# A change to a kernel

A Trainium2 kernel in raw Bass. Each change is traced through the code before it is run; then its result is given, and at the end why.

## The inputs

From the reference program:

~~~python
kernel_name = 'mk_seq_postln_d1_jaxref_r4_b59cee'
_drawn_inputs = setup_inputs
def setup_inputs(seed: int=0):
    np.random.seed(seed)
    _w = jnp.asarray
    def _L0_attn_setup():
        import jax, jax.numpy as jnp
        import numpy as np
        IN_FEATURES = 512
        HEAD_NUM = 64
        D = IN_FEATURES // HEAD_NUM
        SCALE = float(np.sqrt(D))
        key = jax.random.key(seed)
        ks = jax.random.split(key, 9)
        F = IN_FEATURES
        x = jax.random.normal(ks[0], (4, 256, F), dtype=jnp.float32)
        w = lambda k: jax.random.normal(k, (F, F), dtype=jnp.float32) * 0.02
        b = lambda k: jax.random.normal(k, (F,), dtype=jnp.float32) * 0.01
        return {'x': x, 'Wq': w(ks[1]), 'bq': b(ks[2]), 'Wk': w(ks[3]), 'bk': b(ks[4]), 'Wv': w(ks[5]), 'bv': b(ks[6]), 'Wo': w(ks[7]), 'bo': b(ks[8])}
    _L0_attn_in = _L0_attn_setup()
    def _L0_ffn_setup():
        import jax, jax.numpy as jnp
        import numpy as np
        TOPK = 6
        CAP = 256
        ROUTE_SCALE = 1.0
        key = jax.random.key(seed)
        k = jax.random.split(key, 6)
        B, T, C = (2, 512, 512)
        E, H, HS = (64, 64, 128)
        std = 0.01
        return {'x': jax.random.normal(k[0], (B, T, C), jnp.float32), 'w_gate': jax.random.normal(k[1], (C, E), jnp.float32) * std, 'w_shared_up': jax.random.normal(k[2], (C, 2 * HS), jnp.float32) * std, 'w_shared_down': jax.random.normal(k[3], (HS, C), jnp.float32) * std, 'w_up': jax.random.normal(k[4], (E, C, 2 * H), jnp.float32) * std, 'w_down': jax.random.normal(k[5], (E, H, C), jnp.float32) * std}
    _L0_ffn_in = _L0_ffn_setup()
    _d = {'L0_attn_x': _L0_attn_in['x'], 'L0_attn_Wq': _L0_attn_in['Wq'], 'L0_attn_bq': _L0_attn_in['bq'], 'L0_attn_Wk': _L0_attn_in['Wk'], 'L0_attn_bk': _L0_attn_in['bk'], 'L0_attn_Wv': _L0_attn_in['Wv'], 'L0_attn_bv': _L0_attn_in['bv'], 'L0_attn_Wo': _L0_attn_in['Wo'], 'L0_attn_bo': _L0_attn_in['bo'], 'L0_ffn_w_gate': _L0_ffn_in['w_gate'], 'L0_ffn_w_shared_up': _L0_ffn_in['w_shared_up'], 'L0_ffn_w_shared_down': _L0_ffn_in['w_shared_down'], 'L0_ffn_w_up': _L0_ffn_in['w_up'], 'L0_ffn_w_down': _L0_ffn_in['w_down']}
    _x0 = _d['L0_attn_x']
    _d['L0_attn_x'] = jax.random.normal(jax.random.fold_in(jax.random.key(seed), 1), (1, 2048, 512), dtype=_x0.dtype)
    del _x0
    return _d
def setup_inputs(seed=0):
    import zlib
    import numpy as np
    out = dict(_drawn_inputs(seed))
    spreads = {}
    factors = {'L0_attn_Wq': 8.0,
     'L0_attn_bq': 8.0,
     'L0_attn_Wk': 8.0,
     'L0_attn_bk': 8.0,
     'L0_attn_Wv': 7.693,
     'L0_attn_bv': 8.0,
     'L0_attn_Wo': 6.288,
     'L0_attn_bo': 5.907,
     'L0_ffn_w_gate': 8.0,
     'L0_ffn_w_shared_up': 8.0,
     'L0_ffn_w_shared_down': 8.0,
     'L0_ffn_w_up': 8.0,
     'L0_ffn_w_down': 8.0}
    for name, (base, spread) in spreads.items():
        noise = np.random.default_rng([zlib.crc32(name.encode()), seed]).standard_normal(out[name].shape)
        drawn = base * np.exp(spread * noise) if base else spread * noise
        out[name] = jnp.asarray(drawn.astype(out[name].dtype))
    for name, factor in factors.items():
        out[name] = (out[name] * factor).astype(out[name].dtype)
    return out
~~~

## The kernel

This version passes the check below. Parts that the changes do not touch are left out, as marked.

~~~python
from contextlib import ExitStack
from itertools import zip_longest
import numpy as np
import concourse.bass as bass
from concourse import mybir
F32 = mybir.dt.float32
F32R = mybir.dt.float32r
BF16 = mybir.dt.bfloat16
U32 = mybir.dt.uint32
ALU = mybir.AluOpType
ACT = mybir.ActivationFunctionType
AX = mybir.AxisListType
P = 128
BANK = 512
class Counter:
    def __init__(self, handle):
        self.handle, self.count = handle, 0
    def add(self, n):
        self.count += n
        return (self, self.count)
class Queue:
    def __init__(self):
        self.ops, self.seen = [], {}
    def wait(self, *marks):
        for mark in marks:
            if mark is None:
                continue
            counter, value = mark
            if self.seen.get(id(counter), 0) < value:
                self.seen[id(counter)] = value
                self.ops.append(lambda e, h=counter.handle, v=value: e.wait_ge(h, v))
    def do(self, op, counter=None, by=1):
        if counter is None:
            self.ops.append(op)
            return None
        self.ops.append(lambda e, h=counter.handle: op(e).then_inc(h, by))
        return counter.add(by)
    def run(self, e):
        for op in self.ops:
            op(e)
def build(nc, x, Wq, bq, Wk, bk, Wv, bv, Wo, bo, w_gate, w_sup, w_sdown, w_up, w_down, out):
    _, T, C = x.shape
    D = 64
    H = C // D
    SCALE = float(np.sqrt(8.0))
    E = w_gate.shape[1]
    HE = w_down.shape[1]
    HS = w_sdown.shape[0]
    TOPK, CAP, EPS = 6, 256, 1e-5
    KC = C // P
    NT = T // P
    QC = 256
    QT = QC // P
    NCH = T // QC
    HALF = T // 2
    KT4 = T // P // 4
    SKIP = 1 << 17
    ctx = ExitStack()
    with ctx:
        def sb(name, shape, dt=F32, stack=ctx):
            return stack.enter_context(nc.sbuf_tensor(name, shape, dt))
        def counter(name):
            return Counter(ctx.enter_context(nc.semaphore(name)))
        def hbm(name, shape, dt=F32):
            return nc.dram_tensor(name, shape, dt).ap()
# ... lines 66 to 69 left out
        slots = [ctx.enter_context(nc.psum_tensor(f"slot{i}", [P, 2 * BANK], F32)) for i in range(3)]
        pv_acc = ctx.enter_context(nc.psum_tensor("pv_acc", [P, BANK], F32))
        misc = ctx.enter_context(nc.psum_tensor("misc", [P, BANK], F32))
        slot_free = [[], [], []]
        slot_turn = [0]
        def take_slot():
            i = slot_turn[0] % 3
            slot_turn[0] += 1
            return i, slots[i]
        ident = sb("ident", [P, P])
        slot_of = sb("slot_of", [P, NT, TOPK], U32)
        weight_of = sb("weight_of", [P, NT, TOPK])
        half_neg = sb("half_neg", [P, 1])
        att = ExitStack()
        rows_first = ExitStack()
        stage = [sb(f"stage{i}", [P, 2, C], F32, rows_first) for i in range(4)]
        stage_gap = sb("stage_gap", [P, 4, T], F32, rows_first)
        stage += [sb(f"stage{i}", [P, 2, C], F32, rows_first) for i in range(4, NT // 2)]
        rows_first.close()
        k_stack = sb("k_stack", [P, H, T], F32R, att)
        early = ExitStack()
        raw_k = ExitStack()
        w_raw = [sb("w_raw0", [P, KC, C], F32, raw_k)]
        raw_k.close()
        q_hi = [sb("q_hi0", [P, 2 * BANK], F32R, early)]
        q_lo = [sb("q_lo0", [P, 2 * BANK], F32R, early)]
        w_raw += [sb(f"w_raw{i}", [P, KC, C], F32, early) for i in (1, 2)]
        q_hi.append(sb("q_hi1", [P, 2 * BANK], F32R, early))
        q_lo.append(sb("q_lo1", [P, 2 * BANK], F32R, early))
        x_lo = sb("x_lo", [P, NT, KC, P], F32R, early)
        early.close()
        v_pair = sb("v_pair", [P, NT, H, P], F32R, att)
        wo_sb = sb("wo_sb", [P, KC, C], F32, att)
        wg_sb = sb("wg_sb", [P, KC, E], F32, att)
        bo_all = sb("bo_all", [P, C], F32, att)
        before = sb("before", [P, P], BF16, att)
        ones_bf = sb("ones_bf", [P, P], BF16, att)
        iota_e = sb("iota_e", [P, E], F32, att)
        count_so_far = sb("count_so_far", [P, E], BF16, att)
        pro = ExitStack()
        x_hi = sb("x_hi", [P, NT, KC, P], F32R, pro)
        w_hi, w_lo = [None] * 2, [None] * 2
        w_hi[0], w_lo[0] = (sb(name, [P, KC, C], F32R, pro) for name in ("w_hi0", "w_lo0"))
        v_rows = ExitStack()
        bv_all = sb("bv_all", [P, C], F32, v_rows)
        v_gap = sb("v_gap", [P, C], F32, v_rows)
        v_plain = [sb(f"v_plain{i}", [P, 2, C], F32, v_rows) for i in range(2)]
        v_rows.close()
        w_hi[1], w_lo[1] = (sb(name, [P, KC, C], F32R, pro) for name in ("w_hi1", "w_lo1"))
        zeros = sb("zeros", [P, C // 2], F32, pro)
        bias_k = sb("bias_k", [P, KC], F32, pro)
        bias_q = sb("bias_q", [P, KC], F32, pro)
        pro.close()
        prob = sb("prob", [P, 2, QT, T], F32, att)
        p_hi = [sb(f"p_hi{i}", [P, 4, QC], F32R, att) for i in range(2)]
        p_lo = [sb(f"p_lo{i}", [P, 4, QC], F32R, att) for i in range(2)]
        q_stack = [sb(f"q_stack{i}", [P, 2, QC], F32R, att) for i in range(2)]
        row_min = sb("row_min", [P, 2, QT, 2], F32, att)
        row_sum = sb("row_sum", [P, 2, QT, 2], F32, att)
        row_inv = sb("row_inv", [P, QT], F32, att)
        scaled = sb("scaled", [P, QC], F32, att)
        moved = sb("moved", [P, QC], F32, att)
        feats = sb("feats", [P, H // 2, QC], F32, att)
        resid = [sb(f"resid{i}", [P, C], F32, att) for i in range(QT)]
        x1_t = sb("x1_t", [P, KC, P], F32, att)
        small = sb("small", [P, 40], F32, att)
        stats, top_sum, top_f = small[:, 0:6], small[:, 6:7], small[:, 7:13]
# ... lines 137 to 145 left out
        NB, NY = 5, 3
# ... lines 147 to 153 left out
        up_hi = [sb(f"up_hi{i}", [P, KC, 2 * HE], F32R) for i in range(2)]
        up_lo = [sb(f"up_lo{i}", [P, KC, 2 * HE], F32R) for i in range(2)]
        sup_hi = sb("sup_hi", [P, KC, 2 * HS], F32R)
        sup_lo = sb("sup_lo", [P, KC, 2 * HS], F32R)
        gate_e = [sb(f"gate_e{i}", [P, CAP]) for i in range(2)]
        gate_g = [sb(f"gate_g{i}", [P, CAP]) for i in range(2)]
        hid = [sb(f"hid{i}", [P, CAP]) for i in range(2)]
        y_out = [sb(f"y_out{i}", [P, 2, C]) for i in range(NY)]
        base = sb("base", [P, NT, C])
        NG, NF = 24, 4
        got = [sb(f"got{i}", [P, C]) for i in range(NG)]
        f_stats = sb("f_stats", [P, 2, 6])
        f_mv = sb("f_mv", [P, NT, 2])
        f_rstd = sb("f_rstd", [P, NT])
        final = [sb(f"final{i}", [P, C]) for i in range(NF)]
        pe, act, dve, pool, sp = Queue(), Queue(), Queue(), Queue(), Queue()
        c_pe = {n: counter(f"pe_{n}") for n in ("fill", "scores", "turned", "pv", "misc")}
        c_act = {n: counter(f"act_{n}") for n in ("hi", "exp", "misc")}
        c_dve = {n: counter(f"dve_{n}") for n in ("min", "lo", "chain")}
        c_pool = {n: counter(f"pool_{n}") for n in ("const", "chain", "lo")}
        d = {n: counter(f"dma_{n}") for n in (
            "wk", "wq", "wv", "bias", "bv", "once", "zero", "qst0", "qst1", "moved", "feats", "resid0", "resid1", "sup", "x0", "x1", "x2", "x3", "x4", "x5", "x6", "x7",
            "q0", "q1", "st", "r0", "r1", "r2", "r3", "r4", "y0", "y1", "y2", "o0", "o1", "o2", "o3")}
        d_got = [counter(f"dma_got{i}") for i in range(NG)]
        def chain(op):
            dve.wait((c_dve["chain"], c_dve["chain"].count))
            return dve.do(op, c_dve["chain"])
        def pool_chain(op):
            pool.wait((c_pool["chain"], c_pool["chain"].count))
            return pool.do(op, c_pool["chain"])
        def bank_product(dst, pairs, start=True, stop=True):
            for n, (a, b) in enumerate(pairs[:-1]):
                pe.do(lambda e, a=a, b=b, n=n: e.matmul(dst, a, b, start=start and n == 0, stop=False))
            a, b = pairs[-1]
            return lambda e: e.matmul(dst, a, b, start=start and len(pairs) == 1, stop=stop)
        pool.do(lambda e: e.memset(ident[:, :], 0.0), c_pool["const"])
        pool.wait((c_pool["const"], 1))
        ident_ready = pool.do(lambda e: e.affine_select(
            out=ident[:, :], in_=ident[:, :], compare_op=ALU.not_equal, fill=1.0, base=0,
            pattern=[[-1, P]], channel_multiplier=1), c_pool["const"])
        zeros_ready = pool.do(lambda e: e.memset(zeros[:, :], 0.0), c_pool["const"])
        pool.do(lambda e: e.memset(half_neg[:, :], -0.5))
        pool.do(lambda e: e.memset(count_so_far[:, :], 0.0))
        pool.do(lambda e: e.iota(iota_e[:, :], [[1, E]], base=0, channel_multiplier=0,
                                 allow_small_or_imprecise_dtypes=True))
        ones_ready = pool.do(lambda e: e.memset(ones_bf[:, :], 1.0), c_pool["const"])
        pool.wait(ones_ready)
        consts = pool.do(lambda e: e.affine_select(
            out=before[:, :], in_=ones_bf[:, :], compare_op=ALU.is_gt, fill=0.0, base=0,
            pattern=[[1, P]], channel_multiplier=-1), c_pool["const"])
        def w_view(w):
            return w.rearrange("(k p) n -> p k n", p=P)
        x_rows = x.rearrange("b (g t p) n -> (b g) p t n", t=2, p=P)
        def load_x(groups):
            return [sp.do(lambda e, g=g: e.dma_start(stage[g][:, :, :], x_rows[g]), d[f"x{g}"], 16) for g in groups]
        x_landed = load_x(range(2))
        wk_in = sp.do(lambda e: e.dma_start(w_raw[0][:, :, :], w_view(Wk)), d["wk"], 16)
        x_landed += load_x(range(2, NT // 2))
        for b, t in ((bk, bias_k), (bq, bias_q)):
            bias_in = sp.do(lambda e, b=b, t=t: e.dma_start(t[:, :], b), d["bias"], 16)
        wq_in = sp.do(lambda e: e.dma_start(w_raw[1][:, :, :], w_view(Wq)), d["wq"], 16)
        wv_in = sp.do(lambda e: e.dma_start(w_raw[2][:, :, :], w_view(Wv)), d["wv"], 16)
        def split_weights(i, landed, *free):
            act.wait(landed, *free)
            rounded = act.do(lambda e: e.activation(w_hi[i % 2][:, :, :], w_raw[i][:, :, :], ACT.Copy), c_act["hi"])
            dve.wait(rounded)
            return dve.do(lambda e: e.tensor_tensor(
                w_lo[i % 2][:, :, :], w_raw[i][:, :, :], w_hi[i % 2][:, :, :].bitcast(F32), ALU.subtract), c_dve["lo"])
        w_split, x_split = [], []
        def turn_x(g):
            i, slot = take_slot()
            view = slot[:, :].rearrange("p (t k q) -> p t k q", t=2, k=KC)
            pe.wait(ident_ready, x_landed[g], *slot_free[i])
            for t in range(2):
                for k in range(KC):
                    last = (lambda e, g=g, t=t, k=k, view=view: e.transpose(
                        view[:, t, k, :], stage[g][:, t, k * P:(k + 1) * P], ident[:, :]))
                    if (t, k) == (1, KC - 1):
                        x_read = pe.do(last, c_pe["fill"])
                    else:
                        pe.do(last)
            act.wait(x_read)
            tiles = slice(2 * g, 2 * g + 2)
            rounded = act.do(lambda e, view=view, tiles=tiles: e.activation(x_hi[:, tiles, :, :], view, ACT.Copy), c_act["hi"])
            dve.wait(rounded)
            x_split.append(dve.do(lambda e, view=view, tiles=tiles: e.tensor_tensor(
                x_lo[:, tiles, :, :], view, x_hi[:, tiles, :, :].bitcast(F32), ALU.subtract), c_dve["lo"]))
            slot_free[i] = [x_split[-1]]
        turn_x(0)
# ... lines 243 to 246 left out
        sp.wait(zeros_ready)
        zero_row = zeros[:, :].unsqueeze(1).to_broadcast([P, 4, C // 2])
        disp_pieces = disp_hbm.rearrange("(g p t) (u n) -> g p (t u) n", p=P, t=2, u=2)
        zero_pieces = [lambda e, g=g: e.dma_start(disp_pieces[g], zero_row) for g in range(E * CAP // (P * 2))]
        def zero_some(count):
            for _ in range(count):
                if zero_pieces:
                    sp.do(zero_pieces.pop(0), d["zero"], 16)
        q_stored = [None] * 2
        def three_products(a, b):
            return [(a[0], b[0]), (a[0], b[1]), (a[1], b[0])]
        for n_w, (name, bias) in enumerate((("k", bias_k), ("q", bias_q))):
            halves = range(T // (2 * BANK))
            for g, pair in ([(g, pair) for g in halves for pair in range(H // 2)] if name == "k" else
                            [(g, pair) for pair in range(H // 2) for g in halves]):
                if len(x_split) < NT // 2:
# ... lines 263 to 273 left out
                if name == "k":
                    zero_some(4)
                    for odd in range(2):
                        h, hi, lo = 2 * pair + odd, slice(odd * D, (odd + 1) * D), slice((1 - odd) * D, (2 - odd) * D)
                        act.wait(made, bias_in)
                        rounded = act.do(lambda e, h=h, hi=hi, slot=slot, tok=tok, bias=bias, pair=pair: e.activation(
                            k_stack[hi, h, tok], slot[hi, :], ACT.Identity, bias=bias[hi, pair:pair + 1]), c_act["hi"])
                        dve.wait(rounded)
                        slot_free[i] = [dve.do(lambda e, h=h, hi=hi, lo=lo, slot=slot, tok=tok, bias=bias, pair=pair:
                                              e.scalar_tensor_tensor(
                            out=k_stack[lo, h, tok], in0=slot[hi, :], scalar=bias[hi, pair:pair + 1],
                            in1=k_stack[hi, h, tok].bitcast(F32), op0=ALU.add, op1=ALU.subtract), c_dve["lo"])]
                else:
                    zero_some(2)
                    qh, ql = q_hi[g % 2], q_lo[g % 2]
                    act.wait(made, bias_in, q_stored[g % 2])
                    rounded = act.do(lambda e, slot=slot, bias=bias, pair=pair, qh=qh: e.activation(
                        qh[:, :], slot[:, :], ACT.Identity, bias=bias[:, pair:pair + 1]), c_act["hi"])
                    dve.wait(rounded)
                    slot_free[i] = [dve.do(lambda e, slot=slot, bias=bias, pair=pair, qh=qh, ql=ql: e.scalar_tensor_tensor(
                        out=ql[:, :], in0=slot[:, :], scalar=bias[:, pair:pair + 1],
                        in1=qh[:, :].bitcast(F32), op0=ALU.add, op1=ALU.subtract), c_dve["lo"])]
                    sp.wait(*slot_free[i])
                    for part, src in ((0, qh), (1, ql)):
                        q_stored[g % 2] = sp.do(lambda e, src=src, part=part, pair=pair, tok=tok: e.dma_start(
                            q_hbm[pair, part, :, tok], src[:, :].bitcast(F32)), d[f"qst{g % 2}"], 16)
                if (name, g, pair) == ("k", 1, 0):
                    w_split.append(split_weights(1, wq_in))
            if name == "k":
                w_split.append(split_weights(2, wv_in, made))
                for a, b in ((wo_sb[:, :, :], w_view(Wo)), (wg_sb[:, :, :], w_view(w_gate)),
                             (bo_all[:, :], bo.partition_broadcast(P))):
                    once_in = sp.do(lambda e, a=a, b=b: e.dma_start(a, b), d["once"], 16)
        sp.wait(made)
        bv_in = sp.do(lambda e: e.dma_start(bv_all[:, :], bv.partition_broadcast(P)), d["bv"], 16)
        v_split = [[], []]
        for g in range(NT // 2):
            zero_some(2)
            i, slot = take_slot()
            pe.wait(w_split[2], *slot_free[i])
            for t in range(2):
                last = bank_product(slot[:, t * BANK:(t + 1) * BANK], [ab for k in range(KC) for ab in three_products(
                    [xt[:, 2 * g + t, k, :] for xt in (x_hi, x_lo)], [w[0][:, k, :] for w in (w_hi, w_lo)])])
                made = pe.do(last, c_pe["fill"])
            vp = v_plain[g % 2]
            dve.wait(made, bv_in, *v_split[g % 2])
            added = dve.do(lambda e, slot=slot, vp=vp: e.tensor_tensor(
                vp[:, :, :], slot[:, :].rearrange("p (t n) -> p t n", t=2),
                bv_all[:, :].unsqueeze(1).to_broadcast([P, 2, C]), ALU.add), c_dve["chain"])
            slot_free[i] = [added]
            act.wait(added)
            for t in range(2):
                src = vp[:, t, :].rearrange("p (h c) -> p h c", h=H)
                rounded = act.do(lambda e, g=g, t=t, src=src: e.activation(
                    v_pair[:, 2 * g + t, :, 0:D], src, ACT.Copy), c_act["hi"])
            pool.wait(rounded)
            dve.wait(rounded)
            for t in range(2):
                src = vp[:, t, :].rearrange("p (h c) -> p h c", h=H)
                op = (lambda e, g=g, t=t, src=src: e.tensor_tensor(
                    v_pair[:, 2 * g + t, :, D:P], src, v_pair[:, 2 * g + t, :, 0:D].bitcast(F32), ALU.subtract))
                v_split[g % 2].append(dve.do(op, c_dve["lo"]) if t else pool_chain(op))
        def barrier():
            marks = [(c, c.count) for c in (*c_pe.values(), *c_act.values(), *c_dve.values(), *c_pool.values(),
                                            *d.values()) if c.count]
            for q in (pe, act, dve, pool, sp):
                q.wait(*marks)
        groups = [(c, h) for c in range(NCH) for h in range(H)]
        q_in, q_read = {}, [None] * 2
        lowest, exp_done, t_read, hi_done, lo_done, pv_read = {}, {}, {}, {}, {}, [None] * 2
        copy_read = {}
        misc_free = [None]
        pv_free = [None]
        def load_q(m):
            c, h = groups[m]
            sp.wait(q_read[m % 2])
            src = q_hbm[h // 2, :, (h % 2) * D:(h % 2 + 1) * D, c * QC:(c + 1) * QC].rearrange("s c q -> c s q")
            for half in (slice(0, D), slice(D, P)):
                q_in[m] = sp.do(lambda e, half=half: e.dma_start(q_stack[m % 2][half, :, :].bitcast(F32), src),
                                d[f"q{m % 2}"], 16)
        def scores(m, u):
# ... lines 355 to 359 left out
            for n in range(2):
                pe.wait(*slot_free[i][:n + 1])
                for part in range(2):
# ... lines 363 to 366 left out
                    if (n, part) == (1, 1):
                        made = pe.do(op, c_pe["scores"])
                    else:
                        pe.do(op)
            q_read[m % 2] = made
            return i, slot, made
        def keep_scores(m, u, i, slot, made):
            half, j = divmod(u, QT)
            dve.wait(made, t_read.get((m - 2, half)), copy_read.get((m - 2, half)))
            first = 3.0e38 if half == 0 else row_min[:, m % 2, j, 0:1]
            if half:
                dve.wait((c_dve["min"], c_dve["min"].count))
            low = dve.do(lambda e: e.tensor_scalar(
                prob[:, m % 2, j, half * HALF:(half + 1) * HALF], slot[:, :], -1.0 / SCALE, first, ALU.mult, ALU.min,
                accum_out=row_min[:, m % 2, j, half:half + 1]), c_dve["min"])
            slot_free[i] = [low]
            lowest[m, j] = low
        def raise_exp(m, u):
            half, j = divmod(u, QT)
            act.wait(lowest[m, j])
            exp_done[m, j, half] = act.do(lambda e: e.activation(
                prob[:, m % 2, j, half * HALF:(half + 1) * HALF], prob[:, m % 2, j, half * HALF:(half + 1) * HALF],
                ACT.Exp, bias=row_min[:, m % 2, j, 1:2], scale=-1.0,
                accum_out=row_sum[:, m % 2, j, half:half + 1]), c_act["exp"])
        def turn(m, u):
# ... lines 392 to 418 left out
        def split_lo(u, i, view):
            b = u % 2
            for half in range(2 - u % 2):
                dve.wait(hi_done[b, half])
                two = slice(2 * half, 2 * half + 2)
                lo_done[b, half] = dve.do(lambda e, two=two: e.tensor_tensor(
                    p_lo[b][:, two, :], view[:, two, :], p_hi[b][:, two, :].bitcast(F32), ALU.subtract), c_dve["lo"])
            slot_free[i] = [lo_done[b, 0], slot_free[i][0] if u % 2 else lo_done[b, 1]]
        def times_v(m, u):
            c, h = groups[m]
# ... lines 429 to 431 left out
            for t in range(4):
                pe.wait(hi_done[b, t // 2], lo_done[b, t // 2])
                for part, src in enumerate((p_hi[b], p_lo[b])):
# ... lines 435 to 438 left out
                    if (t, part) == (3, 1):
                        pv_read[b] = pe.do(op, c_pe["pv"])
                    else:
                        pe.do(op)
        inv_done = {}
        inverted = {}
        def invert_sums(m):
            dve.wait(*(exp_done[m, j, 1] for j in range(QT)))
            chain(lambda e: e.tensor_tensor(row_inv[:, :], row_sum[:, m % 2, :, 0], row_sum[:, m % 2, :, 1], ALU.add))
            inverted[m] = chain(lambda e: e.reciprocal(row_inv[:, :], row_inv[:, :]))
        def spread_inverse(m):
            pe.wait(inverted[m], misc_free[0])
            for j in range(QT):
                made = pe.do(lambda e, j=j: e.transpose(
                    misc[:, j * P:(j + 1) * P], row_inv[:, j:j + 1].to_broadcast([P, P]), ident[:, :]), c_pe["misc"])
            act.wait(made, feats_done.get(m - 1))
            inv_done[m] = act.do(lambda e: e.activation(scaled[:, :], misc[:, 0:QC], ACT.Copy), c_act["misc"])
            misc_free[0] = inv_done[m]
        feats_read, feats_done, moved_done = [None], {}, [None]
        def finish_group(m):
            dve.wait(inv_done[m], pv_read[1], moved_done[0])
            pv_free[0] = done = dve.do(lambda e: e.tensor_tensor(
                scaled[:, :], pv_acc[:, 0:QC], scaled[:, :], ALU.mult), c_dve["chain"])
            sp.wait(done)
            return done, sp.do(lambda e: e.dma_start(moved[0:D, :], scaled[D:P, :]), d["moved"], 16)
        def join_halves(m, done, lo_in):
            pair, odd = divmod(groups[m][1], 2)
            target = moved[0:D, :] if odd else feats[0:D, pair, :]
            pool.wait(done, lo_in, feats_read[0])
            moved_done[0] = feats_done[m] = pool_chain(lambda e: e.tensor_tensor(
                target, scaled[0:D, :], moved[0:D, :], ALU.add))
            if odd:
                sp.wait(feats_done[m])
                moved_done[0] = feats_done[m] = sp.do(lambda e: e.dma_start(
                    feats[D:P, pair, :], target), d["feats"], 16)
        x_tiles = x.rearrange("b (t p) n -> (b t) p n", p=P)
        x1_stored, scattered, counted = [None], [None], [None]
        scat_counters = [counter("dma_scat")]
        resid_free = [[]] * QT
        resid_in, biased = {}, {}
        def load_resid(c, j):
            sp.wait(*resid_free[j])
            resid_in[j] = sp.do(lambda e: e.dma_start(resid[j][:, :], x_tiles[c * QT + j]), d[f"resid{j}"], 16)
        def bias_resid(j):
            pool.wait(resid_in[j])
            biased[j] = pool_chain(lambda e: e.tensor_tensor(resid[j][:, :], resid[j][:, :], bo_all[:, :], ALU.add))
        def chunk_end(c):
            def steps(count):
                yield from [None] * (2 * count)
            def project(j):
                pe.wait(feats_done[c * H + H - 1], feats_done[c * H + H - 2], misc_free[0])
                made = pe.do(bank_product(misc[:, :], [
                    (feats[:, k, j * P:(j + 1) * P], wo_sb[:, k, :]) for k in range(KC)]), c_pe["misc"])
                feats_read[0] = made
                return made
            def add_resid(j, made):
                dve.wait(made, biased[j])
                misc_free[0] = chain(lambda e: e.tensor_tensor(resid[j][:, :], misc[:, :], resid[j][:, :], ALU.add))
            def measure(j):
                chain(lambda e: e.bn_stats(stats[:, :], resid[j][:, :]))
                chain(lambda e: e.bn_aggr(mean_var[j][:, :], stats[:, :]))
                return chain(lambda e: e.tensor_scalar(mean_var[j][:, 1:2], mean_var[j][:, 1:2], EPS, None, ALU.add))
            def root(j, var):
                pool.wait(var)
                return pool_chain(lambda e: e.tensor_tensor(rstd[j][:, :], mean_var[j][:, 1:2], half_neg[:, :], ALU.pow))
            def dispatch(t, j, rooted):
                dve.wait(rooted)
                x1 = resid[j]
                normed = chain(lambda e: e.tensor_scalar(
                    x1[:, :], x1[:, :], mean_var[j][:, 0:1], rstd[j][:, 0:1], ALU.subtract, ALU.mult))
                sp.wait(normed)
                stored = x1_stored[0] = sp.do(lambda e: e.dma_start(x1_hbm[t * P:(t + 1) * P, :], x1[:, :]), d["st"], 16)
                yield
                pe.wait(normed, misc_free[0])
                for k in range(KC):
                    made = pe.do(lambda e, k=k: e.transpose(
                        misc[:, k * P:(k + 1) * P], x1[:, k * P:(k + 1) * P], ident[:, :]), c_pe["misc"])
                yield
                act.wait(made, (c_dve["chain"], c_dve["chain"].count))
                misc_free[0] = flipped = act.do(lambda e: e.activation(
                    x1_t[:, :, :], misc[:, :].rearrange("p (k q) -> p k q", k=KC), ACT.Copy), c_act["misc"])
                yield
                pe.wait(flipped, misc_free[0])
                gated = made = pe.do(bank_product(misc[:, 0:E], [(x1_t[:, k, :], wg_sb[:, k, :]) for k in range(KC)]),
                                     c_pe["misc"])
                yield
                act.wait(made, (c_dve["chain"], c_dve["chain"].count))
                misc_free[0] = raised = act.do(lambda e: e.activation(score[:, :], misc[:, 0:E], ACT.Exp, scale=-1.0),
                                               c_act["misc"])
                yield from steps(1)
                dve.wait(raised)
                chain(lambda e: e.tensor_scalar(score[:, :], score[:, :], 1.0, None, ALU.add))
                chain(lambda e: e.reciprocal(score[:, :], score[:, :]))
                yield from steps(1)
# ... lines 533 to 537 left out
                chain(lambda e: e.tensor_tensor(
                    onehot[:, :, :], iota_e[:, :].unsqueeze(1).to_broadcast([P, TOPK, E]),
                    top_f[:, :].unsqueeze(2).to_broadcast([P, TOPK, E]), ALU.is_equal))
                yield from steps(1)
                dve.wait(counted[0])
                mask = chain(lambda e: e.tensor_reduce(
                    picked[:, :], onehot[:, :, :].rearrange("p k e -> p e k"), AX.X, ALU.max))
                yield from steps(1)
                chain(lambda e: e.tensor_reduce(top_sum[:, :], top[:, 0:TOPK], AX.X, ALU.add))
                chain(lambda e: e.reciprocal(top_sum[:, :], top_sum[:, :]))
                yield from steps(1)
                chain(lambda e: e.tensor_scalar(top[:, 0:TOPK], top[:, 0:TOPK], top_sum[:, 0:1], None, ALU.mult))
                yield
                pe.wait(mask, misc_free[0], counted[0])
                made = pe.do(bank_product(misc[:, 0:E], [
                    (before[:, :], picked[:, :]), (ones_bf[:, :], count_so_far[:, :])]), c_pe["misc"])
                yield
                pool.wait(made, mask)
                counted[0] = pool_chain(lambda e: e.tensor_tensor(
                    count_so_far[:, :], count_so_far[:, :], picked[:, :], ALU.add))
                dve.wait(made)
                misc_free[0] = chain(lambda e: e.tensor_tensor(
                    onehot[:, :, :], onehot[:, :, :], misc[:, 0:E].unsqueeze(1).to_broadcast([P, TOPK, E]), ALU.mult))
                yield from steps(1)
                dve.wait(scattered[0])
                chain(lambda e: e.tensor_reduce(place[:, :], onehot[:, :, :], AX.X, ALU.add))
                yield from steps(1)
                chain(lambda e: e.tensor_scalar(over[:, :], place[:, :], float(CAP), float(SKIP), ALU.is_ge, ALU.mult))
                chain(lambda e: e.scalar_tensor_tensor(out=slot_f[:, :], in0=top_f[:, :], scalar=float(CAP),
                                                       in1=place[:, :], op0=ALU.mult, op1=ALU.add))
                to_go = chain(lambda e: e.tensor_tensor(scat[:, :], slot_f[:, :], over[:, :], ALU.add))
                yield
                yield "x1_t is free"
                pool.wait(to_go, normed, (d["zero"], d["zero"].count))
                for k in range(TOPK):
                    scattered[0] = pool.do(lambda e, k=k: e.indirect_dma_start(
                        disp_hbm, bass.IndirectOffsetOnAxis(scat[:, k:k + 1], 0), x1[:, :], None,
                        bounds_check=E * CAP - 1, oob_is_err=False), scat_counters[0], 16)
                    if k == 3:
                        chain(lambda e: e.tensor_scalar(over[:, :], place[:, :], float(CAP - 1), None, ALU.min))
                        chain(lambda e: e.scalar_tensor_tensor(
                            out=slot_of[:, t, :], in0=top_f[:, :], scalar=float(CAP), in1=over[:, :],
                            op0=ALU.mult, op1=ALU.add))
                    if k == TOPK - 1:
                        chain(lambda e: e.scalar_tensor_tensor(
# ... lines 583 to 595 left out
            made = project(1)
            yield
            add_resid(1, made)
            rooted = root(0, var)
            yield from steps(1)
            var = measure(1)
            yield from steps(1)
            first = dispatch(c * QT, 0, rooted)
            for said in first:
                yield
                if said:
                    break
                if var:
                    rooted, var = root(1, var), None
            for _ in zip_longest(first, dispatch(c * QT + 1, 1, rooted)):
                yield
        side_work = []
        def side_step():
            for work in side_work[:]:
                if next(work, "over") == "over":
                    side_work.remove(work)
        sp.wait(added, (d["qst0"], d["qst0"].count), (d["qst1"], d["qst1"].count))
        load_q(0)
        load_q(1)
        barrier()
        pe.wait(once_in)
        pool.wait(once_in)
        STEPS, LAG = 4, 6
        later = []
        last = len(groups) * STEPS
        for s in range(last + LAG + 2):
            m, u = divmod(s - LAG, STEPS)
            mv, uv = divmod(s - LAG - 1, STEPS)
            if 0 <= s - LAG < last:
                turned_quad = turn(m, u)
            if s < last:
                made_scores = scores(s // STEPS, s % STEPS)
                if s % STEPS == STEPS - 1 and s // STEPS + 2 < len(groups):
                    load_q(s // STEPS + 2)
            side_step()
            if 0 <= s - LAG < last:
                split_lo(u, *turned_quad)
            if LAG < s <= last + LAG:
                times_v(mv, uv)
                if uv == STEPS - 1:
                    later.append((s + 1, lambda mv=mv, halves=finish_group(mv): join_halves(mv, *halves)))
                    chunk, head = groups[mv]
                    if head == H - 2:
# ... lines 644 to 659 left out
        for q in (act, dve, pool, sp):
            q.wait((c_pe["scores"], c_pe["scores"].count), (c_pe["pv"], c_pe["pv"].count))
        sup_in = None
        for a, b in ((sup_w[:, :, :], w_view(w_sup)), (sdown_w[:, :], w_sdown)):
            sup_in = sp.do(lambda e, a=a, b=b: e.dma_start(a, b), d["sup"], 16)
        act.wait(sup_in)
        rounded = act.do(lambda e: e.activation(sup_hi[:, :, :], sup_w[:, :, :], ACT.Copy), c_act["hi"])
        dve.wait(rounded)
        sup_split = dve.do(lambda e: e.tensor_tensor(
            sup_lo[:, :, :], sup_w[:, :, :], sup_hi[:, :, :].bitcast(F32), ALU.subtract), c_dve["lo"])
        x1_rows = x1_hbm.rearrange("(g t p) n -> g p t n", t=2, p=P)
        disp_rows = disp_hbm.rearrange("(g t p) n -> g p t n", t=2, p=P)
        y_rows = y_hbm.rearrange("(g t p) n -> g p t n", t=2, p=P)
        items = [("shared", g) for g in range(NT // 2)] + [("expert", e) for e in range(E)]
        rows_in, rows_done, turned_in, up_split, up_done, hid_done, down_done = {}, {}, {}, {}, {}, {}, {}
        y_stored = [None] * NY
        up_bank, up_free = [pv_acc, misc], [pv_free[0], None]
        def load_rows(n):
            kind, g = items[n]
            b = n % NB
            if n >= NB:
                sp.wait(*rows_done[n - NB])
            src = x1_rows if kind == "shared" else disp_rows
            if kind == "expert":
                sp.do(lambda e: e.dma_start(up_w[b][:, :, :], w_up[g].rearrange("(k p) n -> p k n", p=P)), d[f"r{b}"], 16)
                sp.do(lambda e: e.dma_start(down_w[b][:, :], w_down[g]), d[f"r{b}"], 16)
                sp.wait(scattered[0])
            else:
                sp.wait(x1_stored[0])
            rows_in[n] = sp.do(lambda e: e.dma_start(rows[b][:, :, :], src[g]), d[f"r{b}"], 16)
        def flip_rows(n):
# ... lines 691 to 694 left out
            for k in range(KC):
                for t in range(2):
                    made = (lambda e, k=k, t=t: e.transpose(view[:, k, t, :], rows[b][:, t, k * P:(k + 1) * P], ident[:, :]))
                    if (k, t) == (KC - 1, 1):
                        made = pe.do(made, c_pe["turned"])
                    else:
                        pe.do(made)
            rows_done[n] = [made]
# ... lines 703 to 777 left out
        N = len(items)
        AHEAD, SIDE = NB - 1, 4
        CLEAR = NCH - 1
        def beside(count):
            for _ in range(count):
                side_step()
        loaded = 0
        for n in range(-2, N):
# ... lines 786 to 804 left out
            beside(SIDE)
        pool.wait(*((d[f"y{b}"], d[f"y{b}"].count) for b in range(NY)))
        pool.wait(*((c, c.count) for c in (*c_pe.values(), *c_act.values(), *c_dve.values(), *c_pool.values())))
        got_free, got_in = [None] * NG, {}
        out_tiles = out.rearrange("b (t p) n -> (b t) p n", p=P)
        def gather(t):
            for k in range(TOPK):
                for u in (t, t + 1):
                    g = (u * TOPK + k) % NG
                    pool.wait(got_free[g])
                    got_in[u, k] = pool.do(lambda e, g=g, k=k, u=u: e.indirect_dma_start(
                        got[g][:, :], None, y_hbm, bass.IndirectOffsetOnAxis(slot_of[:, u, k:k + 1], 0),
                        bounds_check=E * CAP - 1, oob_is_err=False), d_got[g], 16)
# ... lines 818 to 831 left out
        def take_root(t, var):
            pool.wait(var)
            return pool_chain(lambda e: e.tensor_tensor(
                f_rstd[:, t:t + 2], f_mv[:, t:t + 2, 1], half_neg[:, :].to_broadcast([P, 2]), ALU.pow))
        def store_normed(t, root):
            for u in (t, t + 1):
                b = u % NF
                dve.wait(root, (d[f"o{b}"], d[f"o{b}"].count))
                normed = dve.do(lambda e, u=u, b=b: e.tensor_scalar(
                    final[b][:, :], base[:, u, :], f_mv[:, u, 0:1], f_rstd[:, u:u + 1], ALU.subtract, ALU.mult),
                    c_dve["chain"])
                sp.wait(normed)
                sp.do(lambda e, u=u, b=b: e.dma_start(out_tiles[u], final[b][:, :]), d[f"o{b}"], 16)
# ... lines 845 to 854 left out
        store_normed(NT - 2, take_root(NT - 2, var))
        sp.wait(*((c, c.count) for c in (*d.values(), *d_got, *scat_counters)))
        block = ctx.enter_context(nc.Block())
        block.sync(sp.run)
# ... lines 859 to 862 left out
_INS = ["L0_attn_x", "L0_attn_Wq", "L0_attn_bq", "L0_attn_Wk", "L0_attn_bk", "L0_attn_Wv", "L0_attn_bv",
        "L0_attn_Wo", "L0_attn_bo", "L0_ffn_w_gate", "L0_ffn_w_shared_up", "L0_ffn_w_shared_down",
        "L0_ffn_w_up", "L0_ffn_w_down"]
_OUTS = [((1, 2048, 512), "float32")]
def kernel(**inputs):
# ... lines 868 to 871 left out
    for name in _INS:
# ... lines 873 to 877 left out
        args.append(nc.dram_tensor(f"in_{name}", a.shape, mybir.dt.from_np(a.dtype), kind="ExternalInput").ap())
    for i, (shape, dtype) in enumerate(_OUTS):
        dt = mybir.dt.from_np(np.dtype(dtype))
        args.append(nc.dram_tensor(f"out_{i}", shape, dt, kind="ExternalOutput").ap())
# ... lines 882 to 885 left out
~~~

## The check

Each version is built for the chip and then run in the instruction-level simulator with its race detector on. The run must end, and the outputs must be finite and agree with the reference within bounds. A version can fail by a data race, a semaphore race, a deadlock, NaN or inf, wrong values, a read of memory that it has not written, or a refusal by the build. The simulator fills memory that was never written with NaN and refuses most reads of bytes that still belong to an earlier tile.

## Change 1, to the kernel above

~~~diff
--- before.py
+++ after.py
@@ -111,8 +111,7 @@
         w_hi, w_lo = [None] * 2, [None] * 2
         w_hi[0], w_lo[0] = (sb(name, [P, KC, C], F32R, pro) for name in ("w_hi0", "w_lo0"))
         v_rows = ExitStack()
-        bv_all = sb("bv_all", [P, C], F32, v_rows)
-        v_gap = sb("v_gap", [P, C], F32, v_rows)
+        v_gap = sb("v_gap", [P, 2, C], F32, v_rows)
         v_plain = [sb(f"v_plain{i}", [P, 2, C], F32, v_rows) for i in range(2)]
         v_rows.close()
         w_hi[1], w_lo[1] = (sb(name, [P, KC, C], F32R, pro) for name in ("w_hi1", "w_lo1"))
@@ -212,6 +211,8 @@
         for b, t in ((bk, bias_k), (bq, bias_q)):
             bias_in = sp.do(lambda e, b=b, t=t: e.dma_start(t[:, :], b), d["bias"], 16)
         wq_in = sp.do(lambda e: e.dma_start(w_raw[1][:, :, :], w_view(Wq)), d["wq"], 16)
+        bv_all = wo_sb[:, 0, :]
+        bv_in = sp.do(lambda e: e.dma_start(bv_all, bv.partition_broadcast(P)), d["bv"], 16)
         wv_in = sp.do(lambda e: e.dma_start(w_raw[2][:, :, :], w_view(Wv)), d["wv"], 16)
         def split_weights(i, landed, *free):
             act.wait(landed, *free)
@@ -301,11 +302,9 @@
                     w_split.append(split_weights(1, wq_in))
             if name == "k":
                 w_split.append(split_weights(2, wv_in, made))
-                for a, b in ((wo_sb[:, :, :], w_view(Wo)), (wg_sb[:, :, :], w_view(w_gate)),
+                for a, b in ((wg_sb[:, :, :], w_view(w_gate)),
                              (bo_all[:, :], bo.partition_broadcast(P))):
                     once_in = sp.do(lambda e, a=a, b=b: e.dma_start(a, b), d["once"], 16)
-        sp.wait(made)
-        bv_in = sp.do(lambda e: e.dma_start(bv_all[:, :], bv.partition_broadcast(P)), d["bv"], 16)
         v_split = [[], []]
         for g in range(NT // 2):
             zero_some(2)
@@ -319,7 +318,7 @@
             dve.wait(made, bv_in, *v_split[g % 2])
             added = dve.do(lambda e, slot=slot, vp=vp: e.tensor_tensor(
                 vp[:, :, :], slot[:, :].rearrange("p (t n) -> p t n", t=2),
-                bv_all[:, :].unsqueeze(1).to_broadcast([P, 2, C]), ALU.add), c_dve["chain"])
+                bv_all.unsqueeze(1).to_broadcast([P, 2, C]), ALU.add), c_dve["chain"])
             slot_free[i] = [added]
             act.wait(added)
             for t in range(2):
@@ -614,7 +613,9 @@
             for work in side_work[:]:
                 if next(work, "over") == "over":
                     side_work.remove(work)
-        sp.wait(added, (d["qst0"], d["qst0"].count), (d["qst1"], d["qst1"].count))
+        sp.wait(added)
+        once_in = sp.do(lambda e: e.dma_start(wo_sb[:, :, :], w_view(Wo)), d["once"], 16)
+        sp.wait((d["qst0"], d["qst0"].count), (d["qst1"], d["qst1"].count))
         load_q(0)
         load_q(1)
         barrier()
~~~

### Trace

1. Hunks in order.
   - Hunk 1: `bv_all` leaves the `v_rows` stack, and `v_gap` grows from [P, C] to [P, 2, C].
   - Hunk 2: `bv_all = wo_sb[:, 0, :]`. The bv DMA now sits on SP between the Wq and Wv loads, on semaphore `bv`.
   - Hunk 3: the Wo load leaves the post-k `once` loop. `sp.wait(made)` and the old bv load go away.
   - Hunk 4: the DVE add reads `bv_all.unsqueeze(1)` instead of `bv_all[:, :].unsqueeze(1)`.
   - Hunk 5: `sp.wait(added)`, then the Wo load on `once`, then the waits on `qst0` and `qst1`, then `load_q`.

2. Do addresses shift in `v_rows`? Before the change, `bv_all` took 2 KiB and `v_gap` 2 KiB, so `v_plain0` began at 4 KiB from the stack mark and `v_plain1` ended at 12 KiB. Now `v_gap` alone is 2*512*4 = 4096 bytes, so both `v_plain` buffers keep their places. `v_rows.close()` then puts `w_hi1` at 0..8 KiB and `w_lo1` at 8..16 KiB, as before. No tensor moves and the space total is unchanged.

3. What shares bytes with `wo_sb` when bv is written at the very start? With C=512, T=2048, H=8, KC=4, NT=16, the stage area is 16 + 32 + 16 = 64 KiB. `k_stack` is 8*2048*4 = 65536 bytes, the same span. From the end of `k_stack`, `w_raw0` is 0..8, `q_hi0` 0..4, `q_lo0` 4..8, `w_raw1` 8..16, `w_raw2` 16..24, `q_hi1` 24..28, `q_lo1` 28..32, and `x_lo` 32..64 (16*4*128*4 bytes). After `early.close()`, `v_pair` takes 16*8*128*4 = 64 KiB, 0..64. `wo_sb` is therefore 64..72 KiB, and its row 0 is 64..66.

4. Could the early bv write hit live `x_lo` or `v_pair` bytes? Both end exactly at 64 KiB, where `wo_sb` starts. `wg_sb` and the later `att` and `pro` tensors lie above 72 KiB. The prologue stack therefore has no other owner of 64..66. The tensors allocated after `att` may reuse this area, but their writes belong to the expert phase, after the barrier.

5. Who writes `bv_all` before its first read? `bv_in = sp.do(... e.dma_start(bv_all, bv.partition_broadcast(P)), d["bv"], 16)` gives mark 16. `dve.wait(made, bv_in, *v_split[g % 2])` precedes the g=0 add. It is the only DMA on that semaphore, and the Trainium skill's page "DMA: Bandwidth & Descriptors" says that the full 16 means all data has landed. The element count is 512 per partition on both sides. The index `[:, 0, :]` gives a [P, C] pattern, which unsqueezes to [P, 1, C] and broadcasts to [P, 2, C]. A VectorE add with PSUM in0 and an SBUF in1 is legal: one tensor input is in PSUM.

6. Can the Wo DMA overwrite row 0 while an add still reads bv? The adds are g=0..7, each `dve.do(..., c_dve["chain"])`. On the printed lines nothing else counts on `chain` in the prologue, so `added` carries 1 at g=0, 4 at g=3 and 8 at g=7. `sp.wait(added)` comes after the loop, so it demands 8. All eight increments come from completed VectorE instructions, and 8 cannot be reached with one missing. The Wo DMA is issued after that wait, so no read of bv remains.

7. Is the write of Wo ordered after the write of bv? Both come from SP, and issue order there gives nothing: the same page says that two DMAs through one engine are not ordered. The order is carried instead by a chain: bv lands, DVE passes `bv_in`, the add finishes, SP passes `added`, and Wo is issued. That closes write after write.

8. What did the removed `sp.wait(made)` also hold? It stood before the old bv load, because the old `bv_all` overlapped `w_hi1`, which the q products read. The new target does not overlap it. The following SP work consists of the `zero_some(2)` stores, which read `zeros` and write `disp_hbm`, neither tied to `made`. The last consumer of the order is `load_q`, whose `q_stack0` and `q_stack1` take 0..4 KiB of the `w_hi1` area: `prob` covers `x_hi` (32 KiB), and `p_hi` with `p_lo` cover `w_hi0` and `w_lo0` (16 KiB).

9. Is `load_q` still ordered after the q products' reads of `w_hi1`? `added` at g=7 waits on that group's `made`, which PE issues after every q matmul. The tensor engine page states that matmuls start and complete in program order. The ACT and DVE accesses of `w_hi1` precede the q products through `w_split`. `q_stack` now overlaps only the never-accessed `v_gap` within `v_rows`, where it earlier overlapped `bv_all`. The q stores read back from HBM are covered by the `qst0` and `qst1` waits, still before `load_q(0)`.

10. `once` counts: wg gives 16, bo gives 32, Wo gives 48. The Wo line rebinds `once_in` to 48. `barrier()` collects `c.count` after that, so every queue waits for 48, and 48 needs all three DMAs complete. No printed wait asks for 32, where completions of different DMAs could stand in for each other. `bias` stays at 32, unchanged.

11. Is every row of `wo_sb` valid at `project`? The Wo load writes [P, 4, 512] whole, row 0 included. PE passes the barrier and `pe.wait(once_in)` before any projection. `chunk_end` is partly left out, but its printed `project` reads `wo_sb[:, k, :]` under those waits. `bo_all` and `wg_sb` fall under the same 48.

12. Can SP block? `sp.wait(added)` needs DVE at g=7, which needs `bv_in`, issued long before, and PE, ACT and Pool. Their SP inputs (x, weights, bias) are issued earlier too. `zero_some` runs 8*4 + 8*2 + 8*2 = 64 pieces, matching 64*256/256, and none depends on later SP work. The Wo DMA waits for nothing in the main loop. There is no cycle.

13. Neighbours of the early bv load: the Wq load goes to 8..16 KiB and Wv to 16..24 KiB, neither touching 64..66. The local alias `bv_all` is bound before every lambda that uses it, and no printed line rebinds it. The old name's indexed form `bv_all[:, :]` is gone from the printed lines.

14. Weighing: no fault followed from any step. The riskiest new access is the Wo DMA over the row that held bv. `sp.wait(added)` at value 8 closes it, and the chain through `bv_in` orders the two writes. The forecast is that the version passes.

Verdict before the run: it passes the check (chance of passing: 95 in 100).

### Result

The version failed with a data race.

~~~text
RaceCondition: Single-core race (core 0)
WRITE(v_pair) without proper synchronization with prior op READ(q_hi0) that updates dma_qst0 to 112, but this WRITE only waited on dma_qst0 >= 96. The prior op is SDMA packets on HWDGE queue of SP (qSPDynamicHW) engines 0,1,2,3,4,5,6,7,8,9,10,11,12,13,14,15 (#74 on engine 0).
Prior Instruction I-134 :  SP DMACopy wait:S[dve_lo]>=34 out=[dt.float32@q_hbm_set+1572864:[[2048, 128], [1, 1024]]] in=[dt.float32@q_hi0_set:[[1024, 128], [1, 1024]]] queue=qSPDynamicHW mode=Copy oob_is_err=True cce_op=AluOpType.bypass single_packet=False ant_dge_precooked=True  update:S[dma_qst0]+=16
Current Instruction I-2881 : ACT Activation wait:S[dve_chain]>=1 out=[dt.float32r@v_pair_set:[[16384, 128], [128, 8], [1, 64]]] in=[dt.float32@v_plain0_set:[[1024, 128], [1, 512]], 0, 1, 0] func=ActivationFunctionType.Copy  update:S[act_hi]++1
~~~

## Trying a fix

The message sets ACT's first write of `v_pair` against an SP store still reading `q_hi0`. That is the pair 3, part 0 store, whose mark on `dma_qst0` is 112. ACT had waited only for 96, pair 2's last mark, before refilling `q_hi0`. `v_pair` covers `q_hi0`, `q_lo0`, `q_hi1` and `q_lo1`. The old bv load followed the q stores in SP's rings, so its writes came after their reads, and `bv_in` carried that through DVE and `added` to ACT. Hunk 2 moved it ahead of them; `dve_chain` >= 1 now proves nothing about pair 3's stores. Both final store marks must precede `v_pair` writes. ACT's wait before rounding serves all three writers, since DVE and Pool wait for `rounded`; moving bv back would undo the change.

~~~diff
--- before.py
+++ after.py
@@ -321,5 +321,5 @@
                 bv_all.unsqueeze(1).to_broadcast([P, 2, C]), ALU.add), c_dve["chain"])
             slot_free[i] = [added]
-            act.wait(added)
+            act.wait(added, *q_stored)
             for t in range(2):
                 src = vp[:, t, :].rearrange("p (h c) -> p h c", h=H)
~~~

`q_stored` holds the last mark of each parity, 4 pairs times 2 stores times 16, so ACT waits for 128 on `qst0` and on `qst1`. All four q buffers are then read before any `v_pair` write. The stores depend only on earlier q work, so no cycle arises, and no count or address moves. The remaining risk is another order that the old bv load carried; the `w_hi1` area is still held by `made`. Chance of passing: 93 in 100.

The patched version passed the check.

The run confirms the repair as a whole: ACT now passes both stores' last marks before `v_pair` is written. It was not run on a chip. It cures the fault and leaves bv's early load in place. "Both final store marks must precede `v_pair` writes" is too broad: group 0 needs `qst0`, and `qst1` is first needed at group 3, so for `qst1` the wait at group 0 is stricter than the shared bytes require.

## Why change 1 failed

The page "DMA: Bandwidth & Descriptors" carries the deciding rule: within one queue of one engine, a later write follows an earlier read. The old bv load gave the q stores that cover: the message lists engines 0 to 15 for the store, and by the same page's rule a load with 128 partitions on both sides also runs on all 16, so it had a later write in every ring that a store used. Without completion or queue order, a store's source must not be overwritten. On a chip the store could read V values into `q_hbm`; how often is not run.

The trace in hindsight. Step 8 failed. It asked what the removed `sp.wait(made)` held, but not what the old position of the bv DMA held, and asserted that "The last consumer of the order is `load_q`". An earlier consumer was ACT's write of `v_pair[:, 2 * g + t, :, 0:D]`. Step 3 had already computed both spans, `q_hi0` 0..4 and `v_pair` 0..64, but step 4 tested only bv's new bytes against them.

The `qst0` and `qst1` waits cited in step 9 stand after the whole v loop, too late for group 0. Step 7 used the lack of write ordering and did not ask about the same page's read guarantee. Step 5 checked only that the early `bv_in` still proved that bv had landed. Asking which wait covers the last `q_stored` marks before group 0's write of `v_pair` would have exposed the race. Step 14's claim of no fault falls with step 8. Step 2's "No tensor moves" is also wrong as worded, though harmless: `bv_all` moves into `wo_sb` and `v_gap` starts 2 KiB lower, while the buffers after them stay. Step 3's address arithmetic holds.

To carry over. When a DMA is moved earlier on its issuing queue, list the DMAs it used to follow and check whether a wait on it was the only order protecting their source buffers from reuse. Test each such buffer against every tensor that later shares its bytes.
